# A change to a kernel

A Trainium2 kernel in raw Bass. Each change is traced through the code before it is run; then its result is given, and at the end why.

## The inputs

From the reference program:

~~~python
kernel_name = 'mk_decoder_preln_d2_seqx_r8_a07fb5'
~~~

The reference program's inputs, by name, type and shape:

~~~text
x: float32 [1, 1024, 128]
ctx_768: float32 [1, 6404, 96]
L0_attn_w_q: float32 [128, 128]
L0_attn_w_k: float32 [128, 128]
L0_attn_w_v: float32 [128, 128]
L0_attn_w_o: float32 [128, 128]
L0_xattn_wq: float32 [128, 128]
L0_xattn_bq: float32 [128]
L0_xattn_wk: float32 [96, 128]
L0_xattn_bk: float32 [128]
L0_xattn_wv: float32 [96, 128]
L0_xattn_bv: float32 [128]
L0_xattn_wo: float32 [128, 128]
L0_xattn_bo: float32 [128]
L0_ffn_rw1: float32 [128, 512]
L0_ffn_rb1: float32 [512]
L0_ffn_rw2: float32 [512, 8]
L0_ffn_rb2: float32 [8]
L0_ffn_W1: float32 [8, 128, 512]
L0_ffn_b1: float32 [8, 512]
L0_ffn_W2: float32 [8, 512, 128]
L0_ffn_b2: float32 [8, 128]
L1_attn_Wq: float32 [128, 128]
L1_attn_bq: float32 [128]
L1_attn_Wdown: float32 [128, 32]
L1_attn_bdown: float32 [32]
L1_attn_Wup: float32 [32, 256]
L1_attn_bup: float32 [256]
L1_attn_Wout: float32 [128, 128]
L1_attn_bout: float32 [128]
L1_xattn_w_q: float32 [128, 1024]
L1_xattn_w_kv: float32 [96, 2048]
L1_xattn_w_out: float32 [1024, 128]
L1_xattn_b_out: float32 [128]
L1_ffn_Wg: float32 [128, 8]
L1_ffn_bg: float32 [8]
L1_ffn_W1: float32 [8, 128, 512]
L1_ffn_W2: float32 [8, 512, 128]
L1_ffn_W3: float32 [8, 128, 512]
~~~

## The kernel

This version passes the check below. Parts that the changes do not touch are left out, as marked.

~~~python
from contextlib import ExitStack
import numpy as np
import concourse.bass as bass
from concourse import mybir
from concourse.alu_op_type import AluOpType as ALU
F32, BF16, F32R = mybir.dt.float32, mybir.dt.bfloat16, mybir.dt.float32r
ACT = mybir.ActivationFunctionType
AX = mybir.AxisListType.X
P = 128
T, D = 1024, 128
TT = T // P
HALF = 512
HALVES = T // HALF
HEADS, DH = 16, D // 16
NCTX, DC = 6404, 96
KT = -(-NCTX // P)
NPAD = KT * P
# ... lines 18 to 20 left out
GROUP = 4
GROUPS = HEADS // GROUP
# ... lines 23 to 26 left out
DH2 = 64
FF, FC, EXPERTS = 512, 4, 8
LATENT = 32
class Mem:
# ... lines 31 to 37 left out
    def sb(self, name, shape, dtype=F32):
        return self.stack.enter_context(self.nc.sbuf_tensor(f"{self.prefix}_{name}", shape, dtype))
    def sem(self, name):
        self.sems.append(self.nc.alloc_semaphore(name=f"{self.prefix}_{name}"))
        return self.sems[-1]
def chained(engine, sem):
    count = [0]
# ... lines 45 to 49 left out
def flat(t):
    return t.rearrange("p a b -> p (a b)")
# ... lines 52 to 61 left out
        turned, copied = m.sem("turned"), m.sem("copied")
# ... lines 63 to 98 left out
    RING = 3
# ... lines 100 to 109 left out
        v_filled, v_copied, ones_set = s.sem("v_filled"), s.sem("v_copied"), s.sem("ones_set")
# ... lines 111 to 193 left out
def attend_small_heads(nc, name, PS, ident, kparts, qparts, Vall, Kst, Qst, Vst, O, nkeys, masks, spare=None):
    scale = 1.0 / float(np.sqrt(DH))
    causal = masks is not None
    NT = -(-nkeys // P)
    NCH = -(-nkeys // HALF)
    PIECE = 4
    PIECES = -(-NCH // PIECE)
    UNITS = GROUPS * HALVES
    QT = HALF // P
    RING, PV, SIDE, BANKS = 3, 4, 5, 3
    AHEAD = 4 if causal else 10
# ... lines 205 to 210 left out
        items = []
# ... lines 212 to 221 left out
    STEPS = base[UNITS]
    unit_of = [n for n in range(UNITS) for _ in range(tiles_of(n))]
    maxima = [item for n in range(UNITS) for item in items_of(n)]
    ends = [len([i for i in maxima if i[1] <= n]) for n in range(UNITS)]
    lead = ends[0] + AHEAD
    first = maxima[:ends[0]] + [("t", 0, 0), ("t", 0, 1)] + maxima[ends[0]:lead]
    plan, taken, turned = [], lead, 1
    for j in range(STEPS):
        n = unit_of[j]
        goal = ends[n + 1] + AHEAD if n + 1 < UNITS else len(maxima)
        before = ends[n] + AHEAD
        goal = before + -(-(goal - before) * (j + 1 - base[n]) // tiles_of(n))
        goal = min(len(maxima), goal)
        items = maxima[taken:goal]
# ... lines 236 to 241 left out
        taken = max(taken, goal)
# ... lines 243 to 245 left out
    last_items = [("o", UNITS - 1)]
    order = first + [item for items in plan for item in items] + last_items
    assert [i for i in order if i[0] == "m"] == maxima
    place, freed, n_dve, n_neg = {}, [], 0, 0
    for item in order:
# ... lines 251 to 262 left out
    def bank(p):
        return SIDE + p % BANKS
# ... lines 265 to 267 left out
    with ExitStack() as stack:
        m = Mem(nc, stack, name)
        prob = m.sb("prob", [P, RING, GROUP, HALF])
        top_piece = m.sb("top_piece", [P, 2, 4 * QT, NCH])
        top = m.sb("top", [P, 2, 4 * QT])
# ... lines 273 to 277 left out
        max_scored, dve_freed, top_ready = m.sem("max_scored"), m.sem("dve_freed"), m.sem("top_ready")
        top_turned, negated = m.sem("top_turned"), m.sem("negated")
        scored, exped, pv_done = m.sem("scored"), m.sem("exped"), m.sem("pv_done")
# ... lines 281 to 316 left out
        def _(pe):
            def wait_place(p):
                if p >= BANKS:
                    who, count = freed[p - BANKS]
                    pe.wait_ge(dve_freed if who == "dve" else negated, count)
            def take(item):
                p, n = place[item], item[1]
                g = n // HALVES
                if item[0] == "m":
                    c, a, qt, w = item[2:]
# ... lines 327 to 340 left out
                    for s in range(2):
                        rows = slice(64 * s, 64 * s + 64)
                        i = pe.matmul(PS[:, bank(p + s), 0:w], Qst[rows, g % 2, a, at:at + P],
                                      Kst[rows, g % 2, a, c * HALF:c * HALF + w], start=True, stop=True,
                                      tile_position=(64 * s, 0))
# ... lines 346 to 369 left out
            def score(j, a):
                n, e = unit_of[j], 2 * j + a
                g, kt = n // HALVES, j - base[n]
                if kt == 0 and a == 0:
                    pe.wait_ge(negated, 4 * (n + 1))
                if e >= 2:
                    pe.wait_ge(exped, e - 1)
                first_col = kt * P - n % HALVES * HALF
                masked = causal and first_col >= 0
                for s in range(2):
                    rows = slice(64 * s, 64 * s + 64)
                    i = pe.matmul(PS[:, 2 * (e % 2) + s, :], Kst[rows, g % 2, a, kt * P:(kt + 1) * P],
                                  Qst[rows, g % 2, a, cols(n)], start=True, stop=not masked, tile_position=(64 * s, 0))
                if masked:
                    identb, _, by_key = masks
                    for s in range(2):
                        i = pe.matmul(PS[:, 2 * (e % 2) + s, :], identb[:, :],
                                      by_key[:, HALF - P - first_col:2 * HALF - P - first_col], start=False, stop=True)
                i.then_inc(scored, 1)
            def weigh(j):
                n = unit_of[j]
                kt = j - base[n]
                pe.wait_ge(exped, 2 * (j + 1))
                if kt == 0:
                    if n >= 1:
                        pe.wait_ge(out_copied, n)
                    if n % HALVES == 0:
                        pe.wait_ge(staged, n // HALVES + 1)
                for k in range(GROUP):
                    i = pe.matmul(PS[32 * k:32 * k + 32, PV, :], Vst[:, kt, k, :], prob[:, j % RING, k, :],
                                  start=(kt == 0), stop=(kt == tiles_of(n) - 1), tile_position=(0, 32 * k))
                i.then_inc(pv_done, 1)
            for item in first:
                take(item)
            for j in range(STEPS):
                score(j, 0)
                score(j, 1)
                items = plan[j]
# ... lines 408 to 417 left out
        def _(act):
            def negate(item):
                n, a = item[1], item[2]
                act.wait_ge(top_turned, turn_number[item] + 1)
                for s in range(2):
                    r = 64 * s + ROW
                    act.activation(Qst[r:r + 1, n // HALVES % 2, a, cols(n)], PS[r:r + 1, bank(place[item]), :], ACT.Copy,
                                   scale=-1.0).then_inc(negated, 1)
            def copy_out(n):
                act.wait_ge(pv_done, base[n + 1])
                if n >= 1:
                    act.wait_ge(out_turned, n)
                act.activation(heads_out[:, :], PS[:, PV, :], ACT.Copy).then_inc(out_copied, 1)
# ... lines 431 to 450 left out
        def _(dve):
            def take(item):
                p, n = place[item], item[1]
                if item[0] == "m":
                    c, a, qt, w = item[2:]
# ... lines 456 to 464 left out
                elif item[0] == "o":
# ... lines 466 to 469 left out
                    turned = PS[:, bank(p), :].rearrange("p (t j c) -> p t j c", t=QT, j=GROUP)
# ... lines 471 to 474 left out
                    dve.tensor_tensor(out.rearrange("p t (j d) -> p t j d", d=DH), turned[:, :, :, 0:DH],
                                      inv[:, :, :].unsqueeze(3).to_broadcast([P, QT, GROUP, DH]),
                                      ALU.mult).then_inc(dve_freed, 1)
            dve.memset(top_piece[:, :, :, :], MASKED).then_inc(pieces_set, 1)
# ... lines 479 to 486 left out
def project_out(nc, name, PS, O, x, w, bias_row, ones_row, ident):
    with ExitStack() as stack:
        m = Mem(nc, stack, name)
        OT = m.sb("OT", [P, T])
        turned, copied, summed, added = m.sem("turned"), m.sem("copied"), m.sem("summed"), m.sem("added")
        block = stack.enter_context(nc.Block())
        @block.tensor
        def _(pe):
            for t in range(TT):
                i = pe.transpose(PS[:, t // 4, (t % 4) * P:(t % 4 + 1) * P], O[:, t, :], ident[:, :])
                if t % 4 == 3:
                    i.then_inc(turned, 1)
            pe.wait_ge(copied, 2)
# ... lines 500 to 504 left out
            i.then_inc(summed, 1)
        @block.scalar
        def _(act):
            for b in range(2):
                act.wait_ge(turned, b + 1)
                act.activation(OT[:, b * HALF:(b + 1) * HALF], PS[:, b, :], ACT.Copy).then_inc(copied, 1)
        @block.vector
# ... lines 512 to 520 stand in the diff
        if n < TT:
            return engine.tensor_tensor(buffer.rearrange("p (h g d) -> p h g d", h=HEADS, g=HEADS),
                                        q[:, t, :, :].unsqueeze(2).to_broadcast([P, HEADS, HEADS, DH]),
                                        k[:, t, :, :].unsqueeze(1).to_broadcast([P, HEADS, HEADS, DH]), ALU.mult)
        return engine.tensor_tensor(buffer.rearrange("p (h d g) -> p h d g", h=HEADS, d=DH),
                                    att[:, t, :, :].unsqueeze(2).to_broadcast([P, HEADS, DH, HEADS]),
                                    v[:, t, :, :].rearrange("p g d -> p d g").unsqueeze(1).to_broadcast(
                                        [P, HEADS, DH, HEADS]), ALU.mult)
    with ExitStack() as stack:
        m = Mem(nc, stack, name)
        wq, wdown = m.sb("wq", [P, D]), m.sb("wdown", [P, LATENT])
# ... lines 532 to 534 left out
        raw_q, raw_k = m.sb("raw_q", [P, TT, D]), m.sb("raw_k", [P, TT, HEADS, DH])
        v = m.sb("v", [P, TT, HEADS, DH])
        q, k = m.sb("q", [P, TT, HEADS, DH]), m.sb("k", [P, TT, HEADS, DH])
        t1, t2 = m.sb("t1", [P, TT, HEADS, HQ]), m.sb("t2", [P, TT, HEADS, HQ])
        u1, u2 = m.sb("u1", [P, TT, HEADS, HQ]), m.sb("u2", [P, TT, HEADS, HQ])
# ... lines 540 to 545 stand in the diff
        multiplied, reduced, shifted, exped, divided = (
            m.sem("multiplied"), m.sem("reduced"), m.sem("shifted"), m.sem("exped"), m.sem("divided"))
        block = stack.enter_context(nc.Block())
        @block.sync
        def _(sp):
# ... lines 551 to 556 stand in the diff
            for hf in range(HALVES):
                i = pe.matmul(PS[0:LATENT, hf, :], wdown[:, :], xnT[:, hf * HALF:(hf + 1) * HALF],
                              start=True, stop=True)
            i.then_inc(lat_filled, 1)
            for t in range(TT):
                at = PS[:, 2 + t // 4, (t % 4) * P:(t % 4 + 1) * P]
                pe.matmul(at, xnT[:, t * P:(t + 1) * P], wq[:, :], start=True, stop=False)
                i = pe.matmul(at, ones_row, bq[:, :], start=False, stop=True)
            i.then_inc(filled, 1)
            pe.wait_ge(lat_ready, 1)
            pe.wait_ge(one_set, 1)
            for t in range(TT):
# ... lines 569 to 574 stand in the diff
            act.activation(latent[0:LATENT, :], flat(PS[0:LATENT, 0:2, :]), ACT.Identity,
                           bias=bdown[:, :]).then_inc(lat_ready, 1)
            act.wait_ge(filled, 1)
            act.activation(flat(raw_q[:, :, :]), flat(PS[:, 2:4, :]), ACT.Copy).then_inc(copied, 1)
            act.wait_ge(filled, 2)
# ... lines 580 to 588 stand in the diff
            x1, x2 = src[:, :, :, 0:HQ], src[:, :, :, HQ:DH]
            step(engine.tensor_tensor(a, x1, cos, ALU.mult))
            step(engine.tensor_tensor(b, x2, sin, ALU.mult))
# ... lines 592 to 594 left out
            engine.tensor_tensor(dst[:, :, :, HQ:DH], a, b, ALU.add).then_inc(done, 1)
        @block.gpsimd
        def _(pool):
            pool.memset(latent[LATENT:LATENT + 1, :], 1.0).then_inc(one_set, 1)
            pool.wait_ge(copied, 2)
# ... lines 600 to 610 left out
        def _(dve):
            step = chained(dve, chain)
            dve.wait_ge(copied, 1)
# ... lines 614 to 616 left out
            def reduce(n):
                if n < TT:
                    out, last = att[:, n, :, :].rearrange("p h g -> p (h g)"), DH
                else:
                    out, last = O[:, n - TT, :], HEADS
                if n in of_pool:
                    i = of_pool.index(n)
                    dve.wait_ge(multiplied, i + 1)
                    dve.tensor_reduce(out, prod[:, i % 2, :].rearrange("p (a c) -> p a c", c=last), AX,
                                      ALU.add).then_inc(reduced, 1)
# ... lines 627 to 634 left out
            rows = att[:, :, :, :].rearrange("p t h g -> p (t h) g")
# ... lines 636 to 640 left out
            dve.wait_ge(exped, 1)
            step(dve.tensor_reduce(totr, rows, AX, ALU.add))
            step(dve.reciprocal(totr, totr))
            dve.tensor_tensor(rows, rows, totr.unsqueeze(2).to_broadcast([P, TT * HEADS, HEADS]),
                              ALU.mult).then_inc(divided, 1)
# ... lines 646 to 652 stand in the diff
    MF = -(-NCTX // HALF)
# ... lines 654 to 660 stand in the diff
    maxima = [("m", n, c, qt) for n in range(UNITS) for c in range(MF) for qt in range(QT)]
    PER_UNIT = MF * QT
    first = [("q", 0), ("k", 0, 0), ("q", 1)]
# ... lines 664 to 703 stand in the diff
        if item[0] in ("m", "y"):
# ... lines 705 to 725 stand in the diff
        return slice(f * HALF, min(NPAD, (f + 1) * HALF))
    with ExitStack() as stack:
        m = Mem(nc, stack, name)
# ... lines 729 to 747 stand in the diff
        @block.gpsimd
# ... lines 749 to 766 stand in the diff
                pool.wait_ge(exped, j + 1)
                if kt == 1:
# ... lines 769 to 775 stand in the diff
            def load_in(p):
                cols = slice(p * P, (p + 1) * P)
                sp.dma_start(wk[:, p % 2, :], A["x1_wk"][:, cols]).then_inc(in_loaded[p % 2], 16)
# ... lines 779 to 801 stand in the diff
                if kind in ("m", "y"):
                    wait_place(at + 1)
                if kind == "m":
                    c, qt = item[2:]
                    p = n // HALVES
                    w = min(HALF, NCTX - c * HALF)
                    if qt == 0:
                        if c == 0:
                            pe.wait_ge(hi_copied, hi_count[("q", n)])
                        if n % HALVES == 0:
                            pe.wait_ge(hi_copied, hi_count[("k", p, c)])
                    for s in range(2):
                        ins = pe.matmul(PS[:, bank(at + s), 0:w], q_hi[strip(s), n % QBUFS, qt * P:(qt + 1) * P],
# ... lines 815 to 827 stand in the diff
                        pe.wait_ge(in_loaded[p % 2], 32 * (p // 2 + 1))
                    ins = pe.matmul(PS[:, bank(at), :], wq[:, p % 2, :], xnT[:, hf * HALF:(hf + 1) * HALF],
                                    start=True, stop=True)
                elif kind == "k":
                    p, f = n, item[2]
                    if f == 0:
                        pe.wait_ge(in_loaded[p % 2], 32 * (p // 2 + 1))
# ... lines 835 to 856 stand in the diff
                                            outU[strip(s), n % 2, qt * P:(qt + 1) * P],
                                            wo[strip(s), n // HALVES % 2, :], start=True, stop=True,
                                            tile_position=(s * DH2, 0))
                ins.then_inc(side_filled, 1)
            def score(j):
                n, kt = j // KT, j % KT
                p, hf, b = n // HALVES, n % HALVES, 2 * (j % 2)
# ... lines 864 to 870 stand in the diff
                keys = slice(kt * P, (kt + 1) * P)
                for k, q, start in ((k_hi, q_hi, True), (k_hi, q_lo, False), (k_lo, q_hi, False)):
# ... lines 873 to 909 stand in the diff
            pe.wait_ge(bo_loaded, 16)
            for t in range(TT):
                i = pe.matmul(PS[:, t // 4, (t % 4) * P:(t % 4 + 1) * P], ones_row, bo[:, :], start=True, stop=True)
            i.then_inc(bias_summed, 1)
        @block.scalar
# ... lines 915 to 921 stand in the diff
                    act.activation(q_hi[:, n % QBUFS, :], PS[:, bank(at), :], ACT.Copy).then_inc(hi_copied, 1)
                elif kind == "k":
# ... lines 924 to 955 stand in the diff
                at, kind, n = place[item], item[0], item[1]
                if kind == "m":
                    c, qt = item[2:]
                    w = min(HALF, NCTX - c * HALF)
                    dve.wait_ge(side_filled, filled_count[item])
                    for s in range(2):
                        dve.tensor_reduce(top_piece[:, n % 2, s * QT + qt, c:c + 1], PS[:, bank(at + s), 0:w], AX,
# ... lines 963 to 970 stand in the diff
                                      ALU.subtract).then_inc(dve_freed, 1)
                elif kind == "k":
                    c = chunk(item[2])
                    dve.wait_ge(hi_copied, hi_count[item])
                    dve.tensor_tensor(k_lo[:, n % 2, c], PS[:, bank(at), 0:c.stop - c.start],
                                      k_hi[:, n % 2, c].bitcast(F32), ALU.subtract).then_inc(dve_freed, 1)
                elif kind == "s":
                    dve.wait_ge(side_filled, filled_count[item])
                    if n >= 1:
                        dve.wait_ge(dve_freed, dve_count[("y", n - 1, 1)])
                        dve.wait_ge(added, n * 2 * (QT - 1))
                    dve.reciprocal(inv[:, :], PS[:, bank(at), 0:2 * QT]).then_inc(dve_freed, 1)
                elif kind == "y":
                    dve.wait_ge(side_filled, filled_count[item])
                    dve.wait_ge(dve_freed, dve_count[("s", n)])
                    for s in range(2):
                        if s == 1:
                            dve.wait_ge(dve_freed, dve_count[item + (0,)])
                            dve.wait_ge(added, (n * 2 + 1) * (QT - 1))
                        for j in range(QT):
                            t = n % HALVES * QT + j
                            i = dve.scalar_tensor_tensor(x[:, t, :], PS[:, bank(at + s), j * D:(j + 1) * D],
                                                         inv[:, s * QT + j:s * QT + j + 1], x[:, t, :],
                                                         ALU.mult, ALU.add)
                            i.then_inc(*((added, 1) if j < QT - 1 else (dve_freed, 1)))
            def copy_out(n):
                dve.wait_ge(pv_done, (n + 1) * KT)
                if n >= 2:
                    dve.wait_ge(side_filled, filled_count[("y", n - 2)])
# ... lines 1000 to 1015 stand in the diff
            dve.wait_ge(bias_summed, 1)
            dve.wait_ge(dve_freed, dve_count[last_items[-1] + (1,)])
            dve.wait_ge(added, UNITS * 2 * (QT - 1))
            dve.tensor_tensor(flat(x[:, :, :]), flat(x[:, :, :]), flat(PS[:, 0:2, :]), ALU.add).then_inc(bias_added, 1)
def experts(nc, name, PS, ident, xn, xnT, x, A, ones_row, second):
    W = 3
    with ExitStack() as stack:
# ... lines 1023 to 1037 left out
        order, hot1, hot2, key = (m.sb(n, [P, TT, EXPERTS]) for n in ("order", "hot1", "hot2", "key"))
# ... lines 1039 to 1050 left out
        def _(sp):
            sp.dma_start(bias_g[:, :], A[name + "_bg"]).then_inc(small, 16)
            if second:
                sp.dma_start(wg[:, 0, :], A[name + "_wg"]).then_inc(small, 16)
# ... lines 1055 to 1157 left out
        def _(dve):
# ... lines 1159 to 1185 left out
            with dve.Fori(0, EXPERTS // 2) as i2:
                for u in range(2):
                    e = i2 * 2 + u
                    gate = gates[:, :, bass.ds(e, 1)].to_broadcast([P, TT, D])
                    if second:
                        dve.tensor_tensor(xs[:, :, :], xn[:, :, :], gate, ALU.mult).then_inc(xs_ready, 1)
# ... lines 1192 to 1197 left out
                        dve.tensor_tensor(flat(x[:, :, :]), flat(x[:, :, :]), flat(PS[:, 4:6, :]),
                                          ALU.add).then_inc(y_scaled, 1)
                        dve.wait_ge(y_scaled, e + 1)
                    else:
# ... lines 1202 to 1205 left out
                        dve.tensor_tensor(x[:, :, :], x[:, :, :], scaled[:, :, :], ALU.add).then_inc(y_added, 1)
                        dve.wait_ge(y_added, e + 1)
def decoder(nc, A, out):
    with ExitStack() as stack:
        m = Mem(nc, stack, "k")
        PS = stack.enter_context(nc.psum_tensor("PS", [P, 8, HALF], F32))
        x, xn, xnT = m.sb("x", [P, TT, D]), m.sb("xn", [P, TT, D]), m.sb("xnT", [P, T])
        O = m.sb("O", [P, TT, D])
        ident, identb = m.sb("ident", [P, P]), m.sb("identb", [P, P], BF16)
        ones = m.sb("ones", [1, P])
        ones_row = ones[:, :]
# ... lines 1217 to 1222 stand in the diff
            c = Mem(nc, s_cross, "cross")
            cw, wkv, bq, bo = (c.sb("w", [P, 2, D]), c.sb("wkv", [DC + 1, 2, D]), c.sb("bq", [P, 1]),
                               c.sb("bo", [1, D]))
            Kcross, Qcross = c.sb("Kstack", [P, 2, 2, NPAD], BF16), c.sb("Qstack", [P, 2, 2, T], BF16)
            Vcross = c.sb("Vst", [P, KT, GROUP, 32])
            ctx_loaded, cross_cleared = c.sem("ctx_loaded"), c.sem("cleared")
            def ones_rows(pool, stack_, s, keys, done):
                r = 64 * s + ROW
                return pool.memset(stack_[r:r + 1, :, :, 0:keys], 1.0).then_inc(done, 1)
# ... lines 1232 to 1244 left out
            with ExitStack() as s0:
# ... lines 1246 to 1251 left out
                with ExitStack() as s1:
# ... lines 1253 to 1256 left out
                    def _(sp):
                        sp.dma_start(x[:, :, :], A["x"].rearrange("(t p) d -> p t d", p=P)).then_inc(loaded, 16)
                        sp.dma_start(w[:, :, :], A["self_w"]).then_inc(loaded, 16)
                        for dst, src in ((cw[:, :, :], "x0_w"), (wkv[:, :, :], "x0_wkv"), (bq[:, :], "x0_bq"),
                                         (bo[:, :], "x0_bo")):
                            sp.dma_start(dst, A[src]).then_inc(ctx_loaded, 16)
# ... lines 1263 to 1314 left out
        with ExitStack() as s0:
            a = Mem(nc, s0, "mla")
            wout, bout = a.sb("wout", [P, D]), a.sb("bout", [1, D])
            with ExitStack() as s1:
                b = Mem(nc, s1, "start2")
                loaded = b.sem("loaded")
                block = s1.enter_context(nc.Block())
                @block.sync
                def _(sp):
# ... lines 1324 to 1333 stand in the diff
            b = Mem(nc, s1, "end")
            stored = b.sem("stored")
            block = s1.enter_context(nc.Block())
# ... lines 1337 to 1340 left out
def layouts(i):
    def arr(n):
        return np.asarray(i[n])
    def rows(a, c):
        return a.reshape(c, P, -1).transpose(1, 0, 2)
    z = np.zeros
    ctxT = z((DC + 1, NPAD), np.float32)
# ... lines 1348 to 1374 left out
def kernel(**inputs):
# ... lines 1376 to 1378 left out
    arrays, A = {}, {}
    for name, a in layouts(inputs).items():
        a = np.ascontiguousarray(a)
        arrays[f"in_{name}"] = a
        A[name] = nc.dram_tensor(f"in_{name}", a.shape, mybir.dt.from_np(a.dtype), kind="ExternalInput").ap()
# ... lines 1384 to 1387 left out
~~~

## The check

Each version is built for the chip and then run in the instruction-level simulator with its race detector on. The run must end, and the outputs must be finite and agree with the reference within bounds. A version can fail by a data race, a semaphore race, a deadlock, NaN or inf, wrong values, a read of memory that it has not written, or a refusal by the build. The simulator fills memory that was never written with NaN and refuses most reads of bytes that still belong to an earlier tile.

## Change 1, to the kernel above

~~~diff
--- before.py
+++ after.py
@@ -512,9 +512,12 @@
         def _(dve):
             dve.wait_ge(summed, 1)
             dve.tensor_tensor(flat(x[:, :, :]), flat(x[:, :, :]), flat(PS[:, 2:4, :]), ALU.add).then_inc(added, 1)
-def attend_over_heads(nc, name, PS, xnT, O, A, ones_row):
+def attend_over_heads(nc, name, PS, xnT, O, A, ones_row, ctxT, values):
     HQ = DH // 2
     of_pool = [n for n in range(2 * TT) if n % 3 != 2]
+    VF, STAGES, BEFORE_EXP = -(-KT // 4), 5, 48
+    tiles = [(c, kt) for c in range(2) for kt in range(KT)]
+    pieces = [(c, f) for c in range(2) for f in range(VF)]
     SCORES_OF_POOL = len([n for n in of_pool if n < TT])
     def product(engine, n, buffer, q, k, att, v):
         t = n % TT
@@ -540,6 +543,9 @@
         prod = m.sb("prod", [P, 3, HEADS * HEADS * DH])
         att = m.sb("att", [P, TT, HEADS, HEADS])
         top, total = m.sb("top", [P, TT, HEADS]), m.sb("total", [P, TT, HEADS])
+        wv, stage = m.sb("wv", [DC, HEADS * DH2]), m.sb("stage", [P, STAGES, 4, 4, P])
+        v_loaded, v_filled, v_copied = m.sem("v_loaded"), m.sem("v_filled"), m.sem("v_copied")
+        v_stored = [m.sem(f"v_stored{i}") for i in range(STAGES)]
         loaded, one_set, lat_ready = m.sem("loaded"), m.sem("one_set"), m.sem("lat_ready")
         lat_filled, filled, copied = m.sem("lat_filled"), m.sem("filled"), m.sem("copied")
         chain, pchain, q_ready, k_ready = m.sem("chain"), m.sem("pchain"), m.sem("q_ready"), m.sem("k_ready")
@@ -551,6 +557,16 @@
             for dst, src in ((wq[:, :], A["mla_wq"]), (wdown[:, :], A["mla_wdown"]), (wup[:, :], A["mla_wup"]),
                              (bq[:, :], A["mla_bq"]), (bdown[:, :], A["mla_bdown"]), (trig[:, :, :, :], A["trig"])):
                 sp.dma_start(dst, src).then_inc(loaded, 16)
+            sp.dma_start(wv[:, :], A["x1_wv"]).then_inc(v_loaded, 16)
+            done = 0
+            for i, (c, f) in enumerate(pieces):
+                k = min(4, KT - 4 * f)
+                done += k
+                sp.wait_ge(v_copied, done)
+                sp.dma_start(values[4 * c:4 * c + 4, :, 4 * f:4 * f + k, :].rearrange("q p t d -> p q t d"),
+                             stage[:, i % STAGES, :, 0:k, :]).then_inc(v_stored[i % STAGES], 16)
+            for i in range(STAGES):
+                sp.wait_ge(v_stored[i], 16 * len(pieces[i::STAGES]))
         @block.tensor
         def _(pe):
             pe.wait_ge(loaded, 96)
@@ -569,6 +585,13 @@
                 i = pe.matmul(PS[:, 4 + t // 2, (t % 2) * 2 * D:(t % 2 + 1) * 2 * D], latent[:, t * P:(t + 1) * P],
                               wup[:, :], start=True, stop=True)
             i.then_inc(filled, 1)
+            pe.wait_ge(copied, 3)
+            pe.wait_ge(v_loaded, 16)
+            for i, (c, kt) in enumerate(tiles):
+                if i >= 8:
+                    pe.wait_ge(v_copied, i - 7)
+                pe.matmul(PS[:, i % 8, :], ctxT[0:DC, kt * P:(kt + 1) * P], wv[:, c * HALF:(c + 1) * HALF],
+                          start=True, stop=True).then_inc(v_filled, 1)
         @block.scalar
         def _(act):
             act.wait_ge(lat_filled, 1)
@@ -580,9 +603,21 @@
             kv = PS[:, 4:8, :].rearrange("p b (u h c) -> p (b u) h c", u=2, h=HEADS)
             act.activation(raw_k[:, :, :, :], kv[:, :, :, 0:DH], ACT.Copy).then_inc(copied, 1)
             act.activation(v[:, :, :, :], kv[:, :, :, DH:2 * DH], ACT.Copy).then_inc(copied, 1)
+            def keep(i):
+                c, kt = tiles[i]
+                piece = pieces.index((c, kt // 4))
+                act.wait_ge(v_filled, i + 1)
+                if kt % 4 == 0 and piece >= STAGES:
+                    act.wait_ge(v_stored[piece % STAGES], 16 * (piece // STAGES))
+                act.activation(stage[:, piece % STAGES, :, kt % 4, :],
+                               PS[:, i % 8, :].rearrange("p (q d) -> p q d", q=4), ACT.Copy).then_inc(v_copied, 1)
+            for i in range(BEFORE_EXP):
+                keep(i)
             act.wait_ge(shifted, 1)
             a = att[:, :, :, :].rearrange("p t h g -> p (t h g)")
             act.activation(a, a, ACT.Exp, scale=1.0 / float(np.sqrt(DH))).then_inc(exped, 1)
+            for i in range(BEFORE_EXP, len(tiles)):
+                keep(i)
         def rope(engine, step, dst, src, a, b, done):
             cos = trig[:, 0, :, :].unsqueeze(2).to_broadcast([P, TT, HEADS, HQ])
             sin = trig[:, 1, :, :].unsqueeze(2).to_broadcast([P, TT, HEADS, HQ])
@@ -646,7 +681,7 @@
             dve.wait_ge(divided, 1)
             for n in range(TT, 2 * TT):
                 reduce(n)
-def attend_wide_heads(nc, name, PS, ident, ctxT, xnT, x, O, A, ones_row):
+def attend_wide_heads(nc, name, PS, ident, ctxT, xn, xnT, x, O, A, ones_row, values):
     scale = DH2 ** -0.5
     KF = -(-NPAD // HALF)
     VF = -(-KT // 4)
@@ -654,7 +689,7 @@
     PAIRS = HEADS // 2
     UNITS = PAIRS * HALVES
     QT = HALF // P
-    RING, PV, SIDE, BANKS, QBUFS = 6, 4, 5, 3, 3
+    RING, PV, SIDE, BANKS, QBUFS, VBUFS = 6, 4, 5, 3, 3, 3
     AHEAD = 6
     STEPS = UNITS * KT
     PSf = PS[:, :, :].rearrange("p a b -> p (a b)")
@@ -664,40 +699,34 @@
     for c in range(MF):
         first += [("k", 0, c + 1)] if c + 1 < KF else []
         first += maxima[c * QT:(c + 1) * QT]
-    first += [("v", 0, 0), ("t", 0)] + maxima[PER_UNIT:PER_UNIT + AHEAD]
-    plan, taken, turned = [], PER_UNIT + AHEAD, 1
+    first += [("t", 0)] + maxima[PER_UNIT:PER_UNIT + AHEAD]
+    tiled, whole, taken, turned = [], [], PER_UNIT + AHEAD, 1
     for j in range(STEPS):
         n, kt = j // KT, j % KT
         p = n // HALVES
-        items = []
-        goal = PER_UNIT * (n + 1) + AHEAD + -(-PER_UNIT * (kt + 1) // KT)
-        for item in maxima[taken:goal]:
-            items.append(item)
-        taken = min(len(maxima), max(taken, goal))
-        if n + 1 < UNITS and turned == n + 1 and taken >= PER_UNIT * (n + 2) + 2:
+        if j % 2 == 0:
+            tiled.append([])
+            whole.append([])
+        goal = min(len(maxima), PER_UNIT * (n + 1) + AHEAD + -(-PER_UNIT * (kt + 1) // KT))
+        tiled[-1] += maxima[taken:goal]
+        taken = max(taken, goal)
+        items = whole[-1]
+        if n + 1 < UNITS and turned == n + 1 and taken >= min(len(maxima), PER_UNIT * (n + 2) + 2):
             items.append(("t", n + 1))
             turned += 1
-        elif n + 1 < UNITS and turned == n + 1 and kt == KT - 1:
-            items.append(("t", n + 1))
-            turned += 1
-        if n >= 1 and kt == 7:
+        if n >= 1 and kt == 3:
             items.append(("s", n - 1))
-        if n >= 1 and kt == 9:
+        if n >= 1 and kt == 5:
             items.append(("y", n - 1))
-        if kt % 4 == 2 and kt + 2 < KT:
-            items.append(("v", n, kt // 4 + 1))
-        if kt == KT - 1 and n + 1 < UNITS:
-            items.append(("v", n + 1, 0))
         if kt == 20 and n + 2 < UNITS:
             items.append(("q", n + 2))
         f = (kt - 3) // 6 if n % HALVES == 0 else 8 + (kt - 1) // 6
         if p + 1 < PAIRS and kt == (6 * f + 3 if n % HALVES == 0 else 6 * (f - 8) + 1) and 0 <= f < KF:
             items.append(("k", p + 1, f))
-        plan.append(items)
     last_items = [("s", UNITS - 1), ("y", UNITS - 1)]
-    order = first + [item for items in plan for item in items] + last_items
+    order = first + [item for items in zip(tiled, whole) for part in items for item in part] + last_items
     place, freed = {}, []
-    dve_count, negated_count, value_count = {}, {}, {}
+    dve_count, negated_count = {}, {}
     hi_count = {}
     for item in order:
         place[item] = len(freed)
@@ -705,21 +734,26 @@
             freed += [("dve", len(dve_count) + 1), ("dve", len(dve_count) + 2)]
             dve_count[item + (0,)], dve_count[item + (1,)] = len(dve_count) + 1, len(dve_count) + 2
         elif item[0] == "t":
-            negated_count[item] = 2 * len(negated_count) + 2
+            negated_count[item] = len(negated_count) + 1
             freed.append(("negated", negated_count[item]))
-        elif item[0] == "v":
-            value_count[item] = len(value_count) + 1
-            freed.append(("values", value_count[item]))
         else:
             dve_count[item] = len(dve_count) + 1
             freed.append(("dve", dve_count[item]))
         if item[0] in ("q", "k"):
             hi_count[item] = len(hi_count) + 1
     filled_count = {item: i + 1 for i, item in enumerate(order)}
+    def dve_adds(j):
+        return j % KT % 4 == 3 and 7 <= j % KT
+    sum_count, by_pool, by_dve = [], 0, 0
+    for j in range(STEPS):
+        by_pool, by_dve = by_pool + (not dve_adds(j)), by_dve + dve_adds(j)
+        sum_count.append(by_dve if dve_adds(j) else by_pool)
+    pool_sums = [len([j for j in range((n + 1) * KT) if not dve_adds(j)]) for n in range(UNITS)]
+    dve_sums = [len([j for j in range((n + 1) * KT) if dve_adds(j)]) for n in range(UNITS)]
     def bank(at):
         return SIDE + at % BANKS
     def value_slot(n, f):
-        return (n * VF + f) % 2
+        return (n * VF + f) % VBUFS
     def strip(s):
         return slice(s * DH2, (s + 1) * DH2)
     def chunk(f):
@@ -729,19 +763,22 @@
         k_hi, k_lo = m.sb("k_hi", [P, 2, NPAD], F32R), m.sb("k_lo", [P, 2, NPAD], F32R)
         q_hi, q_lo = m.sb("q_hi", [P, QBUFS, HALF], F32R), m.sb("q_lo", [P, QBUFS, HALF], F32R)
         minus_max, key_ones = m.sb("minus_max", [P, 2, HALF], F32R), m.sb("key_ones", [P, 2, P], F32R)
-        vals = m.sb("vals", [P, 2, 4, P])
-        wk, wq, wv = m.sb("wk", [DC, 2, P]), m.sb("wq", [P, 2, P]), m.sb("wv", [DC, 2, P])
+        vals = m.sb("vals", [P, VBUFS, 4, P])
+        wk, wq = m.sb("wk", [DC, 2, P]), m.sb("wq", [P, 2, P])
         wo, bo, ones_col = m.sb("wo", [P, 2, D]), m.sb("bo", [1, D]), m.sb("ones_col", [P, 1])
         prob, total = m.sb("prob", [P, RING, 2, HALF]), m.sb("total", [P, 2, 2, HALF])
-        top_piece, top = m.sb("top_piece", [P, 2, 2 * QT, MF]), m.sb("top", [P, 2, 2 * QT])
+        top_piece, top = m.sb("top_piece", [P, 2, 2 * QT, MF]), m.sb("top", [P, QT, P])
+        total_dve = flat(xn[:, :, :]).rearrange("p (s q) -> p s q", s=2)
         inv = m.sb("inv", [P, 2 * QT])
         outU = O[:, :, :].rearrange("p (u t) d -> p u (t d)", u=2)
         ones_set, bo_loaded = m.sem("ones_set"), m.sem("bo_loaded")
         in_loaded, out_loaded = ([m.sem("in_loaded0"), m.sem("in_loaded1")],
                                  [m.sem("out_loaded0"), m.sem("out_loaded1")])
         side_filled, hi_copied, dve_freed = m.sem("side_filled"), m.sem("hi_copied"), m.sem("dve_freed")
-        negated, values_copied, top_ready = m.sem("negated"), m.sem("values_copied"), m.sem("top_ready")
-        scored, exped, pv_done, summed = m.sem("scored"), m.sem("exped"), m.sem("pv_done"), m.sem("summed")
+        negated, top_ready = m.sem("negated"), m.sem("top_ready")
+        vals_loaded = [m.sem(f"vals_loaded{i}") for i in range(VBUFS)]
+        scored, exped, pv_done = m.sem("scored"), m.sem("exped"), m.sem("pv_done")
+        summed, dve_summed = m.sem("summed"), m.sem("dve_summed")
         out_copied, added = m.sem("out_copied"), m.sem("added")
         bias_summed, bias_added = m.sem("bias_summed"), m.sem("bias_added")
         block = stack.enter_context(nc.Block())
@@ -749,18 +786,18 @@
         def _(pool):
             pool.memset(key_ones[:, :, :].bitcast(F32), 0.0).then_inc(ones_set, 1)
             pool.wait_ge(ones_set, 1)
-            pool.memset(minus_max[:, :, :].bitcast(F32), 0.0).then_inc(ones_set, 1)
+            pool.memset(top[:, :, :], 0.0).then_inc(ones_set, 1)
             pool.wait_ge(ones_set, 2)
-            for s in range(2):
-                r = slice(s * DH2, s * DH2 + 1)
+            for g in range(4):
+                r = slice(g * 32, g * 32 + 1)
                 pool.memset(key_ones[r, 0, :].bitcast(F32), 1.0).then_inc(ones_set, 1)
-                pool.wait_ge(ones_set, 2 * s + 3)
+                pool.wait_ge(ones_set, 2 * g + 3)
                 pool.memset(key_ones[r, 1, 0:LAST_ROWS].bitcast(F32), 1.0).then_inc(ones_set, 1)
-                pool.wait_ge(ones_set, 2 * s + 4)
+                pool.wait_ge(ones_set, 2 * g + 4)
             pool.memset(ones_col[:, :], 1.0).then_inc(ones_set, 1)
             for j in range(STEPS):
                 n, kt = j // KT, j % KT
-                if kt == 0:
+                if kt == 0 or dve_adds(j):
                     continue
                 rows = P if kt < KT - 1 else LAST_ROWS
                 so_far = total[0:rows, n % 2, :, :]
@@ -769,7 +806,7 @@
                     pool.tensor_tensor(so_far, prob[:, (j - 1) % RING, :, :], prob[:, j % RING, :, :],
                                        ALU.add).then_inc(summed, 2)
                 else:
-                    pool.wait_ge(summed, j)
+                    pool.wait_ge(summed, sum_count[j] - 1)
                     pool.tensor_tensor(so_far, so_far, prob[0:rows, j % RING, :, :], ALU.add).then_inc(summed, 1)
         @block.sync
         def _(sp):
@@ -779,23 +816,31 @@
                 sp.dma_start(wq[:, p % 2, :], A["x1_wq"][:, cols]).then_inc(in_loaded[p % 2], 16)
             def load_out(p):
                 rows = slice(p * P, (p + 1) * P)
-                sp.dma_start(wv[:, p % 2, :], A["x1_wv"][:, rows]).then_inc(out_loaded[p % 2], 16)
                 sp.dma_start(wo[:, p % 2, :], A["x1_wo"][rows, :]).then_inc(out_loaded[p % 2], 16)
             for p in range(2):
                 load_in(p)
                 load_out(p)
             sp.dma_start(bo[:, :], A["x1_bo"]).then_inc(bo_loaded, 16)
-            for p in range(2, PAIRS):
-                sp.wait_ge(scored, (2 * (p - 2) + 1) * KT + 10)
-                load_in(p)
-                sp.wait_ge(scored, (2 * (p - 2) + 2) * KT + 12)
-                load_out(p)
+            for n in range(UNITS):
+                p = n // HALVES + 2
+                for f in range(VF):
+                    i = n * VF + f
+                    if i >= VBUFS:
+                        last = i - VBUFS
+                        sp.wait_ge(pv_done, last // VF * KT + min(KT, 4 * (last % VF) + 4))
+                    k = min(4, KT - 4 * f)
+                    sp.dma_start(vals[:, value_slot(n, f), 0:k, :],
+                                 values[n // HALVES, :, 4 * f:4 * f + k, :]).then_inc(vals_loaded[i % VBUFS], 16)
+                    if f == 5 and n % HALVES == 1 and 1 < p < PAIRS:
+                        load_in(p)
+                    if f == 5 and n % HALVES == 0 and 1 < p - 1 < PAIRS:
+                        load_out(p - 1)
         @block.tensor
         def _(pe):
             def wait_place(at):
                 if at >= BANKS:
                     who, count = freed[at - BANKS]
-                    pe.wait_ge({"dve": dve_freed, "negated": negated, "values": values_copied}[who], count)
+                    pe.wait_ge(dve_freed if who == "dve" else negated, count)
             def side(item):
                 at, kind, n = place[item], item[0], item[1]
                 wait_place(at)
@@ -815,13 +860,9 @@
                                         k_hi[strip(s), p % 2, c * HALF:c * HALF + w], start=True, stop=True,
                                         tile_position=(s * DH2, 0))
                 elif kind == "t":
-                    pe.wait_ge(top_ready, n + 1)
-                    for s in range(2):
-                        r = s * DH2
-                        for qt in range(QT):
-                            ins = pe.matmul(PS[r:r + 1, bank(at), qt * P:(qt + 1) * P],
-                                            top[:, n % 2, s * QT + qt:s * QT + qt + 1], ident[:, :], start=True,
-                                            stop=True, tile_position=(0, r))
+                    pe.wait_ge(top_ready, 2 * (n + 1))
+                    for qt in range(QT):
+                        ins = pe.transpose(PS[:, bank(at), qt * P:(qt + 1) * P], top[:, qt, :], ident[:, :])
                 elif kind == "q":
                     p, hf = n // HALVES, n % HALVES
                     if hf == 0:
@@ -835,22 +876,19 @@
                     c = chunk(f)
                     ins = pe.matmul(PS[:, bank(at), 0:c.stop - c.start], wk[:, p % 2, :], ctxT[0:DC, c],
                                     start=True, stop=True)
-                elif kind == "v":
-                    p, f = n // HALVES, item[2]
-                    if f == 0 and n % HALVES == 0:
-                        pe.wait_ge(out_loaded[p % 2], 32 * (p // 2 + 1))
-                    for t in range(4 * f, min(KT, 4 * f + 4)):
-                        ins = pe.matmul(PS[:, bank(at), t % 4 * P:(t % 4 + 1) * P], ctxT[0:DC, t * P:(t + 1) * P],
-                                        wv[:, p % 2, :], start=True, stop=True)
                 elif kind == "s":
-                    pe.wait_ge(summed, (n + 1) * KT)
+                    pe.wait_ge(summed, pool_sums[n])
+                    pe.wait_ge(dve_summed, dve_sums[n])
                     for s in range(2):
                         for qt in range(QT):
                             k = s * QT + qt
-                            ins = pe.matmul(PS[:, bank(at), k:k + 1], total[:, n % 2, s, qt * P:(qt + 1) * P],
-                                            ones_col[:, :], start=True, stop=True)
+                            pe.matmul(PS[:, bank(at), k:k + 1], total[:, n % 2, s, qt * P:(qt + 1) * P],
+                                      ones_col[:, :], start=True, stop=False)
+                            ins = pe.matmul(PS[:, bank(at), k:k + 1], total_dve[:, s, qt * P:(qt + 1) * P],
+                                            ones_col[:, :], start=False, stop=True)
                 else:
                     pe.wait_ge(out_copied, n + 1)
+                    pe.wait_ge(out_loaded[n // HALVES % 2], 16 * (n // HALVES // 2 + 1))
                     for qt in range(QT):
                         for s in range(2):
                             ins = pe.matmul(PS[:, bank(at + s), qt * D:(qt + 1) * D],
@@ -864,7 +902,6 @@
                 if j >= 2:
                     pe.wait_ge(exped, j - 1)
                 if kt == 0:
-                    pe.wait_ge(negated, negated_count[("t", n)])
                     pe.wait_ge(dve_freed, dve_count[("q", n)])
                 if kt % 4 == 0 and hf == 0:
                     pe.wait_ge(dve_freed, dve_count[("k", p, kt // 4)])
@@ -873,37 +910,46 @@
                     for s in range(2):
                         pe.matmul(PS[:, b + s, :], k[strip(s), p % 2, keys], q[strip(s), n % QBUFS, :],
                                   start=start, stop=False, tile_position=(s * DH2, 0))
-                for s in range(2):
-                    i = pe.matmul(PS[:, b + s, :], key_ones[strip(s), kt // (KT - 1), :], minus_max[strip(s), n % 2, :],
-                                  start=False, stop=True, tile_position=(s * DH2, 0))
-                i.then_inc(scored, 1)
+            def subtract_maxima(j):
+                for b in range(2):
+                    n, kt = (j + b) // KT, (j + b) % KT
+                    if kt == 0:
+                        pe.wait_ge(negated, negated_count[("t", n)])
+                for b in range(2):
+                    n, kt = (j + b) // KT, (j + b) % KT
+                    for s in range(2):
+                        r = 32 * (2 * b + s)
+                        i = pe.matmul(PS[:, 2 * b + s, :], key_ones[r:r + 32, kt // (KT - 1), :],
+                                      minus_max[r:r + 32, n % 2, :], start=False, stop=True, tile_position=(r, 0))
+                    i.then_inc(scored, 1)
             def weigh(j):
                 n, kt = j // KT, j % KT
                 pe.wait_ge(exped, j + 1)
                 if kt == 0 and n >= 1:
                     pe.wait_ge(out_copied, n)
                 if kt % 4 == 0:
-                    pe.wait_ge(values_copied, value_count[("v", n, kt // 4)])
+                    i = n * VF + kt // 4
+                    pe.wait_ge(vals_loaded[i % VBUFS], 16 * (i // VBUFS + 1))
                 for s in range(2):
                     i = pe.matmul(PS[strip(s), PV, :], vals[:, value_slot(n, kt // 4), kt % 4, strip(s)],
                                   prob[:, j % RING, s, :], start=(kt == 0), stop=(kt == KT - 1),
                                   tile_position=(0, s * DH2))
                 i.then_inc(pv_done, 1)
-            pe.wait_ge(ones_set, 7)
+            pe.wait_ge(ones_set, 11)
             for item in first:
                 side(item)
-            for j in range(STEPS):
+            for j in range(0, STEPS, 2):
                 score(j)
-                tiled = [item for item in plan[j] if item[0] == "m"]
-                for item in tiled:
+                score(j + 1)
+                subtract_maxima(j)
+                for item in tiled[j // 2]:
                     side(item)
-                if j % 2 == 1:
-                    if j >= 3:
-                        weigh(j - 2)
+                if j >= 2:
+                    weigh(j - 2)
                     weigh(j - 1)
-                for item in plan[j]:
-                    if item[0] != "m":
-                        side(item)
+                for item in whole[j // 2]:
+                    side(item)
+            weigh(STEPS - 2)
             weigh(STEPS - 1)
             for item in last_items:
                 side(item)
@@ -915,7 +961,7 @@
         def _(act):
             def side(item):
                 at, kind, n = place[item], item[0], item[1]
-                if kind not in ("q", "k", "v", "t"):
+                if kind not in ("q", "k", "t"):
                     return
                 act.wait_ge(side_filled, filled_count[item])
                 if kind == "q":
@@ -924,32 +970,22 @@
                     c = chunk(item[2])
                     act.activation(k_hi[:, n % 2, c], PS[:, bank(at), 0:c.stop - c.start], ACT.Copy
                                    ).then_inc(hi_copied, 1)
-                elif kind == "v":
-                    f = item[2]
-                    k = min(4, KT - 4 * f)
-                    if n >= 1 or f >= 2:
-                        act.wait_ge(pv_done, n * KT + 4 * f - 4 if f >= 2 else
-                                    ((n - 1) * KT + 4 * (VF - 2) + 4 if f == 0 else n * KT))
-                    act.activation(vals[:, value_slot(n, f), 0:k, :].rearrange("p a b -> p (a b)"),
-                                   PS[:, bank(at), 0:k * P], ACT.Copy).then_inc(values_copied, 1)
                 else:
-                    for s in range(2):
-                        r = slice(s * DH2, s * DH2 + 1)
-                        act.activation(minus_max[r, n % 2, :], PS[r, bank(at), :], ACT.Copy, scale=-1.0
-                                       ).then_inc(negated, 1)
-            act.wait_ge(ones_set, 7)
+                    act.activation(minus_max[:, n % 2, :], PS[:, bank(at), :], ACT.Copy, scale=-1.0
+                                   ).then_inc(negated, 1)
             for item in first:
                 side(item)
             for j in range(STEPS):
                 act.wait_ge(scored, j + 1)
                 if j >= RING:
                     act.wait_ge(pv_done, j - RING + 1)
-                    act.wait_ge(summed, j - RING + 1)
+                    act.wait_ge(dve_summed if dve_adds(j - RING) else summed, sum_count[j - RING])
                 b = 2 * (j % 2) * HALF
                 act.activation(prob[:, j % RING, :, :].rearrange("p a b -> p (a b)"), PSf[:, b:b + 2 * HALF], ACT.Exp,
                                scale=scale).then_inc(exped, 1)
-                for item in plan[j]:
-                    side(item)
+                if j % 2 == 1:
+                    for item in whole[j // 2]:
+                        side(item)
         @block.vector
         def _(dve):
             def side(item):
@@ -963,8 +999,12 @@
                                           ALU.max).then_inc(dve_freed, 1)
                     if (c, qt) == (MF - 1, QT - 1):
                         dve.wait_ge(dve_freed, dve_count[item + (1,)])
-                        dve.tensor_reduce(top[:, n % 2, :], top_piece[:, n % 2, :, :], AX, ALU.max
-                                          ).then_inc(top_ready, 1)
+                        if n >= 1:
+                            dve.wait_ge(side_filled, filled_count[("t", n - 1)])
+                        pieces = top_piece[:, n % 2, :, :].rearrange("p (s t) c -> p t s c", s=2)
+                        for g in range(2):
+                            dve.tensor_reduce(top[:, :, g * DH2:(g + 1) * DH2].rearrange("p t (s r) -> p t s r", s=2)
+                                              [:, :, :, 0], pieces, AX, ALU.max).then_inc(top_ready, 1)
                 elif kind == "q":
                     dve.wait_ge(hi_copied, hi_count[item])
                     dve.tensor_tensor(q_lo[:, n % QBUFS, :], PS[:, bank(at), :], q_hi[:, n % QBUFS, :].bitcast(F32),
@@ -1000,16 +1040,27 @@
                 dve.tensor_copy(outU[:, n % 2, :], PS[:, PV, :]).then_inc(out_copied, 1)
             for item in first:
                 side(item)
-            for j in range(STEPS):
+            def add(j):
                 n, kt = j // KT, j % KT
-                if kt == 1 and n >= 1:
-                    copy_out(n - 1)
-                tiled = [item for item in plan[j] if item[0] == "m"]
-                for item in tiled:
+                dve.wait_ge(exped, j + 1)
+                now = prob[:, j % RING, :, :]
+                if kt == 7:
+                    if n >= 1:
+                        dve.wait_ge(side_filled, filled_count[("s", n - 1)])
+                    dve.tensor_copy(total_dve, now).then_inc(dve_summed, 1)
+                else:
+                    dve.wait_ge(dve_summed, sum_count[j] - 1)
+                    dve.tensor_tensor(total_dve, total_dve, now, ALU.add).then_inc(dve_summed, 1)
+            for j in range(0, STEPS, 2):
+                for item in tiled[j // 2]:
                     side(item)
-                for item in plan[j]:
-                    if item[0] != "m":
-                        side(item)
+                for i in (j - 2, j - 1):
+                    if i >= 0 and dve_adds(i):
+                        add(i)
+                    if i >= 0 and i % KT == KT - 1:
+                        copy_out(i // KT)
+                for item in whole[j // 2]:
+                    side(item)
             copy_out(UNITS - 1)
             for item in last_items:
                 side(item)
@@ -1217,6 +1268,7 @@
         ctxT = m.sb("ctxT", [DC + 1, NPAD])
         kparts = nc.dram_tensor("kparts", (PARTS, P, NPAD), BF16, kind="Internal").ap()
         qparts = nc.dram_tensor("qparts", (PARTS, P, T), BF16, kind="Internal").ap()
+        values = nc.dram_tensor("values", (HEADS // 2, P, KT, P), F32, kind="Internal").ap()
         kparts0 = nc.dram_tensor("kparts0", (PARTS, P, T), BF16, kind="Internal").ap()
         qparts0 = nc.dram_tensor("qparts0", (PARTS, P, T), BF16, kind="Internal").ap()
         with ExitStack() as s_cross:
@@ -1324,10 +1376,10 @@
                     sp.dma_start(wout[:, :], A["mla_wout"]).then_inc(loaded, 16)
                     sp.dma_start(bout[:, :], A["mla_bout"]).then_inc(loaded, 16)
                     sp.wait_ge(loaded, 32)
-            attend_over_heads(nc, "mla", PS, xnT, O, A, ones_row)
+            attend_over_heads(nc, "mla", PS, xnT, O, A, ones_row, ctxT, values)
             project_out(nc, "out2", PS, O, x, wout[:, :], bout[:, :], ones_row, ident)
         layernorm(nc, "norm4", x, xn, xnT, ident, PS)
-        attend_wide_heads(nc, "att2", PS, ident, ctxT, xnT, x, O, A, ones_row)
+        attend_wide_heads(nc, "att2", PS, ident, ctxT, xn, xnT, x, O, A, ones_row, values)
         layernorm(nc, "norm5", x, xn, xnT, ident, PS)
         experts(nc, "f1", PS, ident, xn, xnT, x, A, ones_row, True)
         with ExitStack() as s1:
~~~

### Trace

1. Hunks, in order.
 - `attend_over_heads` takes `ctxT, values` and builds `tiles` (102), `pieces` (26), STAGES 5.
 - New buffers `wv`, `stage`; new semaphores `v_loaded`, `v_filled`, `v_copied`, `v_stored[5]`.
 - sync loads `wv` and stores pieces to DRAM `values`; PE makes value tiles in banks 0-7; ACT copies them with `keep`.
 - `attend_wide_heads`: "v" items go, and work is planned per pair of steps (`tiled`, `whole`).
 - "t" becomes four full transposes of `top`, one negated copy each. `minus_max` carries the maxima in rows 0, 32, 64, 96.
 - `dve_adds` splits the key sums between GpSimd (`total`) and VectorE (`total_dve`, in `xn`).
 - `vals` has 3 slots filled by DMA; `load_in`/`load_out` move into that loop; `wv` leaves.
 - "s" accumulates two matmuls per column. `subtract_maxima` covers two steps.
 - `decoder` adds DRAM `values` and the arguments.

2. Constants: KT = 51, NPAD = 6528, VF = KF = MF = 13, UNITS = 16, STEPS = 816, PER_UNIT = 52.

3. Value tiles, PSUM. Could PE overwrite banks still being read? It waits `copied` 3, and the third increment is the copy of `v` from banks 4-7; ACT is strict FIFO, and banks 0-3 were read earlier in that queue. Tile 8 waits `v_copied` 1 and tile 101 waits 94, the count after tile 93 in the same bank. Closed.

4. Staging. Piece 5 reuses slot 0 after `act.wait_ge(v_stored[...], 16 * (piece // STAGES))` = 16; piece 25 waits 80, five stores. sync waits `done`: 4, 8, …, 51 after piece 12 (k = 3), 102 at the end, matching ACT's order. Each store on a slot follows ACT's wait for the previous one, so no two DMAs in flight share a semaphore. The final loop waits 96 for slot 0 and 80 for the others. Destination `values[4*c:4*c+4]` as p q t d matches the `stage` order, and columns c*512+q*128 are pair 4c+q.

5. Can `BEFORE_EXP` stall? The first 48 `keep` calls need PE, sync and DMA only, none of which waits for `shifted` or `exped`. No cycle.

6. Space in the wide block, bytes per partition: k_hi+k_lo 104448; q 12288; minus_max 4096; key_ones 1024; vals 6144; wk, wq, wo 3072; bo 512; ones_col 4; prob 24576; total 8192; top_piece 832; top 2048; inv 32: 167268. Outer: x, xn, xnT, O 16384; ident 512, identb 256, ones 512; ctxT 26112: 43776. Sum 211044. The Trainium skill's SBUF page gives about 208 KiB usable, 212992 bytes. About 1.9 KiB remains; it fits, narrowly. The cross buffers leave with `s_cross`.

7. Plan. `t` for unit n+1 enters when taken ≥ 52(n+2)+2: ceil(52·47/51) = 48, so kt = 46. For unit 15 the cap is 832, reached at kt = 44. Unit 1 starts in pair (50, 51), after pair (46, 47) holding `t`. ACT negates after exp 47, which needs `scored` 48, already given. All maxima of a unit stand in `first` or `tiled` no later than its `t`, and PE, VectorE and `order` all go tiled then whole.

8. `top`. GpSimd zeroes it; does VectorE write after that? Its first write follows `side_filled`, and PE starts only after `ones_set` 11 (2 memsets, 8 row memsets, 1 column). The view `[:, :, :, 0]` selects columns 64g+32s; transposed, rows 0, 32, 64, 96, the rest zero. Rewriting waits `filled_count[("t", n - 1)]`, which PE reaches earlier: t(n-1) is planned at 52n+2 maxima, before m(n)'s last. PE waits `top_ready` 2(n+1), two reduces per unit. Closed; no NaN, since all 128 columns were set.

9. `subtract_maxima`: r = 32(2b+s) takes head s from g = b, into bank 2b+s. `key_ones` has one nonzero row per 32, at exactly r; index kt//50 chooses the short version for kt = 50. Starts 0, 32, 64, 96 are legal row tiles. ACT writes `minus_max` as F32R over all rows, so removing its memset and ACT's `ones_set` wait leaves nothing unwritten.

10. Do row tiles collide in a bank? Bank 2 is scored from rows 0-63, then subtracted from rows 64-95. The skill's PSUM page warns that different row tiles may not write one bank together. Between them stands the r = 0 matmul, needing rows that bank 2's last score occupies, and the tensor page has MATMULs start and finish in program order. So the r = 64 one cannot start while that score is streaming. The drain overlap is not settled by the text.

11. Ring and sums. VectorE takes kt = 7, 11, …, 47 (11 steps), GpSimd 40. GpSimd's kt = 1 increments 2, covering kt = 0; kt = 2 waits `sum_count - 1` = 2. ACT's reuse waits the right semaphore for step j-6, and `pv_done` j-5 for PE. At kt = 7 VectorE overwrites `total_dve` after `side_filled` of s(n-1), which read it. s(n-1) waits 40n on `summed` and 11n on `dve_summed`. `xn` has no other printed use in this block, and norm5 writes it anew.

12. "s" accumulation: each column starts, then accumulates at once, before the next `start=True` clears the bank's bits. Finished columns keep their data.

13. `total` slot n%2 is rewritten at kt = 1 of unit n with no direct wait; `exped` there follows `scored`, which follows s(n-2) in PE order (kt = 3 of unit n-1). Closed.

14. `vals`: load i waits chunk i-3 fully weighed: i = 3 waits 4; i = 15 waits 51 (last = 12, min(51, 52)). PE waits 16(i//3+1) on slot i%3. `load_out(2)` is issued in unit 2 after `pv_done` 102+12; y(1), the last reader of that slot, ran at kt = 5 of unit 2, before weigh of kt = 11. `load_in(2)` comes in unit 1, after pair 0's projections; first used in unit 2. `wo` alone now gives 16 per load, and "y" waits 16(p//2+1).

15. Deadlock at a unit end. n = 1: PE in pair 52 runs weigh(50), then weigh(51) waiting `out_copied` 1. VectorE in pair 52 does `tiled` (issued by PE before weigh), then `copy_out(0)` on `pv_done` 51. It advances. VectorE's add(i) waits exp of the previous pair, which depends only on sums six steps back. The tail runs weigh 814 and 815; neither kt 49 nor 50 is a VectorE add, so none is lost.

16. Forecast: no fault found. The riskiest new access is VectorE's reuse of `xn` as `total_dve` against PE's read in "s", closed by `dve.wait_ge(side_filled, filled_count[("s", n - 1)])`. Remaining doubts are the 1.9 KiB margin and 32-row tiling in F32R. The version is expected to pass.

Verdict before the run: it passes the check (chance of passing: 84 in 100).

### Result

The version passed the check. It also gave the right result on a Trainium2 chip.

## Why change 1 passed

A near version deadlocked:

~~~text
DeadlockException: Deadlock detected!
simulate(): machine quiescent with 13 timeline(s) still parked — deadlock:
  Core 0: PE waits for ACT, ACT waits for PE.
  The program has branches, so an instruction said to be still to come may never run.
  Core 0: PE is stuck at I-33555 (Matmult, kernel.py:922): att2_negated (Sem109) is 15 and must be >= 16. ACT I-37588 (Activation, kernel.py:974) would add 1, but comes 4 instructions after I-37581, where ACT is stuck.
[cut]
~~~

From that version to this one:

~~~diff
--- before.py
+++ after.py
@@ -712,5 +712,5 @@
         taken = max(taken, goal)
         items = whole[-1]
-        if n + 1 < UNITS and turned == n + 1 and (taken >= PER_UNIT * (n + 2) + 2 or kt == KT - 1):
+        if n + 1 < UNITS and turned == n + 1 and taken >= min(len(maxima), PER_UNIT * (n + 2) + 2):
             items.append(("t", n + 1))
             turned += 1
~~~

The easiest place to break is the last handover of maxima. Steps run in pairs, and `subtract_maxima` waits `negated` for both steps of a pair before it gives any `scored`. So ("t", n + 1) must lie in an earlier pair than unit n + 1's first step.

Unit 15 starts at step 15·51 = 765, in pair (764, 765). For n = 14, `PER_UNIT * (n + 2) + 2` is 834, but only 832 maxima exist. `min(len(maxima), ...)` lowers the goal to 832, reached at kt = 44, step 758, pair (758, 759).

The near version could never reach 834. Its `kt == KT - 1` put the item at step 764, in `whole` of pair (764, 765), which PE issues after `subtract_maxima(764)`. PE therefore waits for a copy whose transposes it has not yet issued. The message fits: `att2_negated` is 15 and must be 16, and ACT's increment comes 4 instructions after ACT's own stop. That stop is likely `act.wait_ge(scored, j + 1)`.

The deciding rule comes from the code: PE's in-order loop and these waits.

The trace in hindsight. The forecast was right. Step 7 decided it: "the cap is 832, reached at kt = 44" recounts correctly, since 786 + ceil(52·45/51) = 832, and step 758 precedes pair (764, 765). Step 16 ranked the reuse of `xn` as riskiest; the near run shows this cap as a real hazard.

Step 15 is false in "depends only on sums six steps back": exp j also waits `scored` j + 1 and `pv_done` j - 5. The cycle check still closes, because PE gives these earlier.

Step 10 left the drain overlap unsettled. Step 6's 211044 bytes recount, but left-out lines could add allocations. The passing build settles the space doubt; the right chip result shows no harm from the row tiles in that run.

To carry over. When steps are grouped into pairs that wait for all their inputs first, check that each producer item lies in an earlier pair, above all for the last unit, where a threshold may exceed the number of items that exist.
